# A change to a kernel

A Trainium2 kernel in raw Bass. Each change is traced through the code before it is run; then its result is given, and at the end why.

## The inputs

The reference program's inputs, by name, type and shape:

~~~text
x: float32 [1250, 768]
src: int32 [21250]
dst: int32 [21250]
edge_type_8: int32 [21250]
L0_gnn_W1: float32 [8, 768, 768]
L0_gnn_root1: float32 [768, 768]
L0_gnn_b1: float32 [768]
L0_gnn_W2: float32 [8, 768, 768]
L0_gnn_root2: float32 [768, 768]
L0_gnn_b2: float32 [768]
~~~

## The kernel

This version passes the check below. Parts that the changes do not touch are left out, as marked.

~~~python
import math
from contextlib import ExitStack
from itertools import islice
import concourse.bass as bass
from concourse import mybir
def rgcn_residual_layernorm(nc, x, src, dst, etype, w_all, b1, b2, out):
    f32, f32r, bf16, i32 = mybir.dt.float32, mybir.dt.float32r, mybir.dt.bfloat16, mybir.dt.int32
    f16 = mybir.dt.float16
    ALU, ACT, AX = mybir.AluOpType, mybir.ActivationFunctionType, mybir.AxisListType
    N, D = x.shape
    E = src.shape[0]
    Q = w_all.shape[0]
    R = Q // 2 - 1
    P = 128
    K = D // P
    HALF = D // 2
    T = -(-N // P)
    NT = -(-N // T)
    ROWS = [min(NT, N - t * NT) for t in range(T)]
    LOG_P = P.bit_length() - 1
    EP = max(p for p in range(1, P + 1) if E % p == 0)
    EJ = E // EP
    NB = R * T
    SEG = 2 * T
    MEAN_EDGES = NT * E / N / R
    FULL = int(MEAN_EDGES // P)
    OVER = 2
    BLOCKS = FULL + OVER
    assert FULL == 2 and R == 8
    DIV_SHIFT = 17
    DIV = -(-2 ** DIV_SHIFT // NT)
    assert all(d * DIV >> DIV_SHIFT == d // NT for d in range(N)) and N * DIV < 2 ** 24
    SPILL = -(-E // P)
    SLOTS = BLOCKS * P
    NOWHERE = 1 << 20
    TILES = [FULL] * (R - 2) + [FULL + 1, FULL + OVER]
    PLAIN = FULL * T
    BEHIND = [sum(TILES[:g]) * T for g in range(R + 1)]
    LAYER = BEHIND[R]
    THIRD = R * PLAIN
    OVERS = THIRD + T
    NSPLIT = 4
    EARLY = 3
    SOONER = 6
    NRAW = 5
    NWIDE = NRAW + 2
    AHEAD = 2
    EVEN, PARTS = 112, 2
    assert min(ROWS) > EVEN
    assert PLAIN % NSPLIT == 0 and all(n * T % NRAW == 0 for n in TILES)
    STEPS = 2 * T
    BANKS = 4
    CJ = 10
    CHUNKS = EJ // CJ
    ROOT1 = R - 1
    TABLE_END = R // 2
    TABLE_AT = 2 * STEPS + 10
    assert N < 2048 and TABLE_AT + CHUNKS * 3 // 2 + 1 <= TABLE_END * STEPS
    MEAN1 = R
    ROOT2 = 2 * R
    MEAN2 = Q - 1
    WARM = 12
    EPS = 1e-5
    assert T % 2 == 0 and STEPS % BANKS == 0 and EJ % CJ == 0 and CHUNKS < STEPS and R == 8 and T == 10
    ctx = ExitStack()
    with ctx:
        def sb(name, shape, dt=f32):
            return ctx.enter_context(nc.sbuf_tensor(name, shape, dt))
        def sem(name):
            return ctx.enter_context(nc.semaphore(name))
        y = nc.dram_tensor("y", (R * N, D), f32).ap()
        inv_table = nc.dram_tensor("inv_table", (P * NB, 1), f32).ap()
        table = nc.dram_tensor("spill_table", (P * SPILL, 2), i32).ap()
# ... lines 74 to 77 left out
        w_raw = sb("w_raw", [P, K, HALF])
# ... lines 79 to 94 left out
        before = sb("before", [P, P], bf16)
# ... lines 96 to 114 left out
        def at(name, shape, dt, offset):
            return nc.alloc_sbuf_tensor_at(name, shape, dt, offset=base + offset * 4)
# ... lines 117 to 126 left out
        EF = A0 + max(-(-SEG * EJ * 3 // 16) * 8, CJ * SLOTS)
# ... lines 128 to 133 left out
        KEYED = T * 3 + NB * 2
# ... lines 135 to 141 left out
        prod = ctx.enter_context(nc.psum_tensor("prod", [P, BANKS, 512], f32))
        agg = ctx.enter_context(nc.psum_tensor("agg", [P, 2, 2, 512], f32))
        def block_sums(b):
            return (agg[:, 0, 1, 0:2 * NB], agg[:, 1, 0, 0:2 * NB], agg[:, 1, 1, 0:3 * T],
                    agg[:, 1, 1, P:P + 5 * T])[b]
        def turned(n, hh, t):
            return agg[:, t % 2, hh, 0:HALF] if n == 0 else prod[:, hh, 0:HALF]
# ... lines 149 to 177 left out
        w_loaded = sem("w_loaded")
        first_loaded = sem("first_loaded")
        first_high = sem("first_high")
        w_high_ready = sem("w_high_ready")
        w_low_ready = sem("w_low_ready")
# ... lines 183 to 212 left out
        spill_multiplied = [sem(f"spill_multiplied{l}") for l in range(2)]
        def unit(q, h):
            return 2 * q + h
        def parts_of(t):
            return slice(0, EVEN), slice(EVEN, ROWS[t])
        def behind(g):
            return LAYER * (g // R) + BEHIND[g % R] if isinstance(g, int) else PLAIN * (g - R) + LAYER
        def tiles(g):
            return TILES[g % R] if isinstance(g, int) else FULL
        def folded(g, b):
            return isinstance(g, int) and g % R >= R - 2 and b == tiles(g) - 1
        def scaled(g):
            return isinstance(g, int) and g % R == R - 1
        def first_of(g, t):
            if isinstance(g, int) and g == R - 2:
                return behind(g) + SOONER * TILES[R - 1] + tiles(g) * t
            if isinstance(g, int) and g == R - 1 and t < SOONER:
                return behind(R - 2) + tiles(g) * t
            return behind(g) + tiles(g) * t
        def tile_range(g, t):
            start = first_of(g, t) - behind(g) if isinstance(g, int) else tiles(g) * t
            return range(start, start + tiles(g))
        PAIRED = BEHIND[R - 2]
        def raw_slot(g, i):
            n = behind(g) + i if isinstance(g, int) else LAYER + i
            return n % NWIDE if n < PAIRED else (n - PAIRED) % NRAW
        def loads_of(slot, n):
            return sum(m % NWIDE == slot for m in range(min(n, PAIRED))) + \
                sum((m - PAIRED) % NRAW == slot for m in range(PAIRED, n))
        def loads_before(g, i):
            if isinstance(g, int):
                return loads_of(raw_slot(g, i), behind(g) + i)
            return (g - R) * (PLAIN // NRAW) + loads_of(raw_slot(g, i), LAYER + i)
        def freed_by(g, i):
            if not isinstance(g, int):
                return behind(g) + i - NRAW + 1
            n = behind(g) + i
            return 1 + max([m for m in range(n) if (m % NWIDE if m < PAIRED else (m - PAIRED) % NRAW) == raw_slot(g, i)],
                           default=-1)
        def raw_rows(slot):
            return raw[:, slot, :] if slot < NRAW else x_rows[:, slot - NRAW, :]
        def one_before(g, t):
            if g == R - 2 and t == 0:
                return R - 1, SOONER - 1
            if g == R - 1 and t == 0:
                return R - 3, T - 1
            if g == R - 1 and t == SOONER:
                return R - 2, T - 1
            return (g, t - 1) if t else (g - 1, T - 1)
        def order_of(g, t):
            if isinstance(g, int) and g == R - 2:
                return T * g + SOONER + t
            if isinstance(g, int) and g == R - 1 and t < SOONER:
                return T * (R - 2) + t
            return T * g + t
        def spill_tile(g):
            return SOONER if g < R else 0
        def split_slot(g, i):
            return (i + (behind(g) if isinstance(g, int) else LAYER)) % NSPLIT
        def column_of(r, t, b):
            return (r * T + t) * FULL + b if b < FULL else THIRD + t if isinstance(r, int) and r == 0 else \
                OVERS + t * OVER + b - FULL
        def stored_before(layer, r):
            return layer * (R - 1) + r - 1
        def two_relations(g, r):
            first = 2 if g == 0 else 0
            return lambda s: [("sum", g + n // T, r + n // T, n % T) for n in range(2 * T)
                              if s == first + (STEPS - 1 - first) * n // (2 * T - 1)]
        def pair_of(q):
            return two_relations(2 * (q - TABLE_END), 2 * (q - TABLE_END) + 1)
        def chunks_at(step):
            n = step - TABLE_AT
            return range(n * 2 // 3, min((n + 1) * 2 // 3, CHUNKS)) if n >= 0 else range(0)
        def one_relation(g, r):
            return lambda s: [("sum", g, r, t) for t in range(T) if s == 3 + (STEPS - 4) * t // (T - 1)]
        def sooner_sums(s):
            return [("sum", R - 1, R - 1, t) for t in range(SOONER) if s == 3 + (T - 4) * t // (SOONER - 1)]
        def averaging(g, n):
            def actions(s):
                todo = [("average", g, 0, s - T)] if s >= T else sooner_sums(s) if g < R else []
                if s > T:
                    todo.append(("turn", n, None, s - T - 1))
                return todo
            return actions
        def last_sums(s):
            return [("sum", R - 1, R - 1, t) for t in range(SOONER, T) if s == 4 + 3 * (t - SOONER)]
        def sums_behind(sums, s):
            return sum(len(sums(n)) for n in range(s))
        def completing(s):
            turn = [("turn", 1, None, T - 1)] if s == 0 else [("turn", 2, None, s - T - 1)] if s > T else []
            return last_sums(s) + turn
        def turning_x(s):
            return [("turn", 0, None, s + 2)] if s + 2 < T else []
        def last_turns(s):
            return [("turn", 2, None, T - 1)] if s == 0 else []
        def finishing(s):
            turn = [("turn", 3, None, T - 1)] if s == 0 else []
            return turn + [("sum", 2 * R - 1, R - 1, t) for t in finished(s)]
        SPILL_STEP = (2, 0)
        LEAD = 2
        def last_part(s):
            if s < LEAD:
                return 0, s
            s -= LEAD
            if s < 2 * (T - LEAD):
                return (1, s // 2) if s % 2 == 0 else (0, s // 2 + LEAD)
            return 1, s - (T - LEAD)
        def last_parts(t):
            return [s for s in range(STEPS) if last_part(s)[1] == t]
        def last_pair(t):
            return (prod[:, 2:4, 0:HALF], agg[:, 0, :, 0:HALF], agg[:, 1, :, 0:HALF], prod[:, 0:2, 0:HALF])[t % 4]
        def finished(s):
            return [t for t in range(T) if last_parts(t)[1] == s]
        def banks(shift, turning=False):
            return lambda s: 2 + s % 2 if turning and s >= T else (s + shift) % BANKS
        block = ctx.enter_context(nc.Block())
        @block.sync
        def _(sp):
            def load_unit(q, h):
                u = unit(q, h)
                if not (isinstance(q, int) and u == 0):
                    sp.wait_ge(w_high_ready, u)
                    sp.wait_ge(w_low_ready, u)
                of = ([r - 1 + (r > R // 2) for r in range(1, R)] + [R // 2, R] +
                      list(range(R + 2, 2 * R + 1)) + [R + 1, Q - 1])
                m = of[q] if isinstance(q, int) else q + 1
                w = w_all[bass.ds(m, 1), :, h * HALF:(h + 1) * HALF].rearrange("o (k p) n -> p (o k) n", p=P)
                sp.dma_start(w_raw[:], w).then_inc(w_loaded, 16)
            def store_y(yc, r, s):
                h, t = divmod(s, T)
                sp.wait_ge(y_staged, STEPS * yc + s + 1)
                for rows in parts_of(t):
                    sp.dma_start(y[bass.ds(r * N + t * NT + rows.start, rows.stop - rows.start),
                                   h * HALF:(h + 1) * HALF],
                                 y_stage[rows, s % BANKS, :]).then_inc(y_stored[s % BANKS], 16)
            def relation(q, yc, r):
                for s in range(STEPS):
                    store_y(yc, r, s)
                    if isinstance(q, int) and q == TABLE_END and s == 3:
                        sp.wait_ge(flags_counted, 1)
                        sp.dma_start(inv_table.rearrange("(p k) o -> p (k o)", p=P), inv_count[:])\
                            .then_inc(inv_stored, 16)
                    if s == 8:
                        load_unit(q + 1, 0)
                    if s == 14:
                        load_unit(q + 1, 1)
            def load_x(t):
                if t >= 2:
                    sp.wait_ge(transposed, 2 * (t - 1))
                for rows in parts_of(t):
                    sp.dma_start(x_rows[rows, t % 2, :],
                                 x[t * NT + rows.start:t * NT + rows.stop, :]).then_inc(x_loaded[t % 2], 16)
            first = w_all[0:1, :, 0:HALF].rearrange("o (k p) n -> p (o k) n", p=P)
            sp.dma_start(w_raw[:, 0:K // 2], first[:, 0:K // 2]).then_inc(first_loaded, 16)
            sp.wait_ge(x_cleared, 1)
            load_x(0)
            sp.dma_start(w_raw[:, K // 2:K], first[:, K // 2:K]).then_inc(w_loaded, 16)
            sp.wait_ge(x_cleared, 2)
            load_x(1)
            for n, a in enumerate((dst, etype, src)):
                sp.dma_start(edge_i[:, n, :], a.rearrange("(p j) -> p j", p=EP)).then_inc(keys_loaded, 16)
            load_x(2)
            load_x(3)
            load_unit(0, 1)
            for s in range(STEPS):
                if s + 4 < T:
                    load_x(s + 4)
                store_y(0, 1, s)
                if s == 8:
                    load_unit(1, 0)
                if s == 10:
                    sp.dma_start(bias[:], b1.rearrange("(o n) -> o n", o=1).to_broadcast([P, D]))\
                        .then_inc(bias_loaded, 16)
                if s == 12:
                    sp.wait_ge(consts_set, 1)
                    sp.dma_start(table.rearrange("(p c) w -> p (c w)", p=P),
                                 spilled_edges[:].rearrange("p c w -> p (c w)")).then_inc(table_cleared, 16)
                if s == 14:
                    load_unit(1, 1)
                if s == STEPS - 1:
                    sp.dma_start(y[0:N, :], x).then_inc(x_copied, 16)
            for q in range(1, ROOT1):
                relation(q, q, q + 1)
                if q == TABLE_END:
                    sp.wait_ge(bucket_added, 2 + T)
                    sp.dma_start(bias[:], b2.rearrange("(o n) -> o n", o=1).to_broadcast([P, D]))\
                        .then_inc(bias_loaded, 16)
            load_unit(MEAN1, 0)
            load_unit(MEAN1, 1)
            load_unit(MEAN1 + 1, 0)
            load_unit(MEAN1 + 1, 1)
            for t in range(T):
                sp.wait_ge(relu_done, t + 1)
                for rows in parts_of(t):
                    sp.dma_start(y[t * NT + rows.start:t * NT + rows.stop, :], acc[rows, t, :]).then_inc(h_stored, 16)
            for s in range(STEPS):
                store_y(R - 1, 1, s)
                if s == 8:
                    load_unit(MEAN1 + 2, 0)
                if s == 14:
                    load_unit(MEAN1 + 2, 1)
            with sp.Fori(2, R - 1) as r:
                relation(r + MEAN1, stored_before(1, r), r)
            relation(ROOT2 - 1, stored_before(1, R - 1), R - 1)
            load_unit(MEAN2, 0)
            load_unit(MEAN2, 1)
            for t in range(T):
                sp.wait_ge(*((normed, t + 1) if t < T - 1 else (last_normed, 1)))
                for rows in parts_of(t):
                    sp.dma_start(out[t * NT + rows.start:t * NT + rows.stop, :], acc[rows, t, :])\
                        .then_inc(out_stored, 16)
            sp.wait_ge(out_stored, 16 * PARTS * T)
        @block.gpsimd
        def _(pool):
            steps = [0]
            def link(ins):
                steps[0] += 1
                ins.then_inc(pool_step, 1)
                pool.wait_ge(pool_step, steps[0])
# ... lines 432 to 449 left out
            def wait_y(layer, r):
                for s in range(BANKS):
                    pool.wait_ge(y_stored[s], 16 * PARTS * (STEPS // BANKS) * (stored_before(layer, r) + 1))
            def gather_tile(g, r, t, b, written):
                i = tile_range(g, t)[b]
                at_column = column_of(r, t, b)
                slot = raw_slot(g, i)
                pool.wait_ge(low_ready, NRAW + freed_by(g, i))
                pool.indirect_dma_start(raw_rows(slot), None, y[0:written * N, :],
                                        bass.IndirectOffsetOnAxis(
                                            ap=bucket_index[:, at_column:at_column + 1], axis=0),
                                        bounds_check=row_limit, oob_is_err=False)\
                    .then_inc(raw_loaded[slot], 16)
            def load_scale(i):
                pool.indirect_dma_start(scale[:, i:i + 1], None, inv_table,
                                        bass.IndirectOffsetOnAxis(
                                            ap=scale_index[:].rearrange("p t b -> p (t b)")[:, i:i + 1], axis=0),
                                        bounds_check=inv_limit, oob_is_err=False).then_inc(scale_loaded, 16)
            def gather_relation(g, r, written=R, lookups=None, start=0, stop=T):
                for t in range(start, stop):
                    for b in range(tiles(g)):
                        gather_tile(g, r, t, b, written)
                    if lookups is not None:
                        load_scale(lookups + t)
            def list_spilled():
                pool.wait_ge(table_cleared, 16)
                for j in range(EJ):
                    pool.indirect_dma_start(table, bass.IndirectOffsetOnAxis(ap=position[:, j:j + 1], axis=0),
                                            payload[:, j, :], None,
                                            bounds_check=spill_limit, oob_is_err=False).then_inc(scattered, 16)
                pool.wait_ge(scattered, 16 * EJ)
                pool.dma_start(spilled_edges[:].rearrange("p c w -> p (c w)"),
                               table.rearrange("(p c) w -> p (c w)", p=P)).then_inc(spill_listed, 16)
                pool.wait_ge(spill_listed, 16)
# ... lines 484 to 520 left out
            def load_residual(t):
                pool.dma_start(acc[0:ROWS[t], t, :], x[t * NT:t * NT + ROWS[t], :]).then_inc(residual_loaded[t], 16)
# ... lines 523 to 538 left out
            gather_relation(2 * R - 1, R - 1)
        @block.scalar
        def _(act):
            def high_of_unit(q, h):
                u = unit(q, h)
                act.wait_ge(w_loaded, 16 * (u + 1))
                if not (isinstance(q, int) and q == 0):
                    act.wait_ge(prod_done, T * (u - 1))
                act.activation(w_high[:, h], w_raw[:], ACT.Copy).then_inc(w_high_ready, 1)
            def high_of_tile(g, i, column):
                slot = raw_slot(g, i)
                act.wait_ge(raw_loaded[slot], 16 * (loads_before(g, i) + 1))
                act.wait_ge(tile_used, behind(g) + i + 1)
                if scaled(g):
                    act.wait_ge(scale_loaded, 16 * T * BLOCKS)
                    act.activation(g_high[:, split_slot(g, i), :], raw_rows(slot), ACT.Copy, scale=scale[:, column:column + 1])\
                        .then_inc(high_ready, 1)
                else:
                    act.activation(g_high[:, split_slot(g, i), :], raw_rows(slot), ACT.Copy).then_inc(high_ready, 1)
            def bucket(g, t):
                for b, i in enumerate(tile_range(g, t)):
                    high_of_tile(g, i, tiles(g) * t + b)
            def high_of_turn(n, t):
                for hh in range(2):
                    u = 2 * T * n + 2 * t + hh
                    act.wait_ge(transposed, u + 1)
                    act.activation(h_high[:, 3 * hh:3 * hh + 3, t * P:(t + 1) * P],
                                   turned(n, hh, t).rearrange("p (k n) -> p k n", n=P), ACT.Copy)\
                        .then_inc(h_high_ready, 1)
            def relu(t):
                act.wait_ge(bucket_added, 2 + order_of(R - 1, t) + 1)
                act.wait_ge(root_kept, STEPS + T + t + 1)
                act.activation(acc[:, t, :], acc[:, t, :], ACT.Relu).then_inc(relu_done, 1)
            def average(g, t):
                n = 1 if g < R else 3
                act.wait_ge(tile_used, NSPLIT + first_of(g, t) + tiles(g))
                act.wait_ge(bucket_added, 2 + order_of(g, t))
                if t >= 2:
                    act.wait_ge(transposed, 2 * T * n + 2 * (t - 1))
                act.activation(x_rows[:, t % 2, :].rearrange("p (c n) -> p c n", c=2), agg[:, t % 2, :, 0:HALF],
                               ACT.Copy, scale=inv_count[:, t:t + 1]).then_inc(bucket_added, 1)
            def stage_y(yc, k, s, bank):
                act.wait_ge(prod_done, k + 1)
                if not (isinstance(yc, int) and yc == 0 and s < BANKS):
                    act.wait_ge(y_stored[s % BANKS], 16 * PARTS * ((STEPS // BANKS) * yc + s // BANKS))
                act.activation(y_stage[:, s % BANKS, :], prod[:, bank, 0:HALF], ACT.Copy)\
                    .then_inc(y_staged, 1)
            def matrix(q, yc, bank, actions=lambda s: [], more=True, spilled=None, ahead=False, high_at=1, after=None):
                cut = SPILL_STEP[spilled[0]] if spilled else -1
                order = [(s, a) for s in range(STEPS) for a in actions(s) if a[0] != "turn"]
                ready = n = 0
                for s in range(STEPS):
                    sums = sum(a[0] != "turn" for a in actions(s))
                    turns = [a for a in actions(s) if a[0] == "turn"]
                    n += sums
                    if not ahead or ready == 0:
                        for m in range(ready, n):
                            bucket(order[m][1][1], order[m][1][3])
                        ready = n
                    for _, turn, _, t in turns:
                        if turn == 2:
                            relu(t)
                    if yc is not None:
                        stage_y(yc, STEPS * q + s, s, bank(s))
                    if ahead and sums:
                        last = min(n + 1, len(order))
                        last -= last > n and s <= cut < order[n][0]
                        for m in range(ready, last):
                            bucket(order[m][1][1], order[m][1][3])
                        ready = last
                    for _, turn, _, t in turns:
                        high_of_turn(turn, t)
                    for what, g, _, t in actions(s):
                        if what == "average":
                            average(g, t)
                    if s == high_at:
                        high_of_unit(q, 1)
                    if s == 11 and more:
                        high_of_unit(q + 1, 0)
                    if s == cut:
                        high_spilled(*spilled)
                    if after:
                        after(s)
            def high_spilled(layer, g):
                act.wait_ge(positions_ready, 1)
                n = act.value_load(spill_n[0:1, 0:1], min_val=0, max_val=SPILL)
                with act.If(n > 0):
                    act.wait_ge(tile_used, NSPLIT + first_of(g, spill_tile(g)))
                    with act.Fori(0, n) as i:
                        act.wait_ge(spill_loaded[layer], i * 16 + 16)
                        act.activation(g_high[:, 0, :], raw[:, 0, :], ACT.Copy).then_inc(spill_high[layer], 1)
                        for t in range(T):
                            act.wait_ge(spill_turned[layer], i * T + t + 1)
                            act.activation(g_high[:, 1, :].rearrange("p (c n) -> p c n", c=2),
                                           prod[:, 0:2, 0:HALF], ACT.Copy).then_inc(spill_turned_high[layer], 1)
                act.end_ifs()
            act.wait_ge(first_loaded, 16)
            act.activation(w_high[:, 0, 0:K // 2], w_raw[:, 0:K // 2], ACT.Copy).then_inc(first_high, 1)
            high_of_turn(0, 0)
            act.wait_ge(w_loaded, 16)
            act.activation(w_high[:, 0, K // 2:K], w_raw[:, K // 2:K], ACT.Copy).then_inc(w_high_ready, 1)
            high_of_turn(0, 1)
            matrix(0, 0, banks(0), turning_x)
            matrix(1, 1, banks(0))
            matrix(2, 2, banks(0))
            matrix(3, 3, banks(0))
            for q in range(TABLE_END, ROOT1):
                matrix(q, q, banks(0), pair_of(q))
            matrix(ROOT1, None, None, averaging(R - 2, 1), ahead=True, high_at=4)
            matrix(MEAN1, None, None, completing, spilled=(0, R - 1), ahead=True, high_at=0)
            matrix(MEAN1 + 1, R - 1, banks(2), last_turns)
            with act.Fori(2, R) as r:
                matrix(r + MEAN1, stored_before(1, r), banks(2), one_relation(r + R - 2, None))
            matrix(ROOT2, None, None, averaging(2 * R - 2, 3), ahead=True, high_at=4)
            def deviation(t):
                act.wait_ge(var_ready, t + 1)
                act.activation(std[:, t % 2, 0:1], moments[:, t % 2, 1:2], ACT.Sqrt, bias=eps[:]).then_inc(std_ready, 1)
            def norm(t):
                act.wait_ge(norm_ready, t + 1)
                act.activation(acc[:, t, :], acc[:, t, :], ACT.Identity, bias=shift[:, t % 2, :],
                               scale=std[:, t % 2, 1:2]).then_inc(normed, 1)
            last = 2 * R - 1
            high_of_unit(MEAN2, 1)
            high_of_turn(3, T - 1)
            high_spilled(1, last)
# ... lines 664 to 671 left out
        def _(pe):
            def transpose_half(rows, hh, bank):
                for k in range(3):
                    c = 3 * hh + k
                    mm = pe.transpose(bank[:, k * P:(k + 1) * P], rows[:, c * P:(c + 1) * P], identity[:])
                mm.then_inc(transposed, 1)
            def product(q, h, t, to, open_ended=False):
                n = K * 3
                for k in range(K):
                    for left, right in ((h_high, w_high), (h_high, w_low), (h_low, w_high)):
                        n -= 1
                        mm = pe.matmul(to, left[:, k, t * P:(t + 1) * P], right[:, h, k, :],
                                       start=(k == 0 and left is h_high and right is w_high),
                                       stop=(n == 0 and not open_ended), skip_group_check=open_ended)
                return mm
            def unit_ready(q, h):
                pe.wait_ge(w_high_ready, unit(q, h) + 1)
                pe.wait_ge(w_low_ready, unit(q, h) + 1)
            def last_step(s):
                h, t = last_part(s)
                if t == 0:
                    unit_ready(MEAN2, h)
                if h == 0:
                    pe.wait_ge(h_low_ready, 2 * T * 3 + 2 * t + 2)
# ... lines 696 to 701 left out
                elif h == 0:
                    pe.wait_ge(bucket_added, 2 + T * (2 * R - 1) + t - 3)
                product(MEAN2, h, t, last_pair(t)[:, h, :], open_ended=True).then_inc(prod_done, 1)
            def step(q, s, bank, free):
                h, t = divmod(s, T)
                if t == 0:
                    unit_ready(q, h)
                for wait in free:
                    pe.wait_ge(*wait)
                product(q, h, t, prod[:, bank, 0:HALF]).then_inc(prod_done, 1)
            def bucket(g, t, onto=None):
                par = t % 2
# ... lines 714 to 727 left out
            def sum_rows():
                pe.wait_ge(rows_counted, 1)
                pe.matmul(agg[:, 1, 0, 0:NB], before[0:EP, :], small_bf[0:EP, 1, :], start=True, stop=True)\
                    .then_inc(rows_summed, 1)
            def sum_overs():
                pe.wait_ge(overs_counted, 1)
                pe.matmul(agg[:, 1, 0, 0:T], before[0:EP, :], small_bf[0:EP, 1, 0:T], start=True, stop=True)\
                    .then_inc(overs_summed, 1)
            def sum_flags():
                pe.wait_ge(flags_counted, 1)
                pe.matmul(agg[:, 1, 0, 0:1], before[0:EP, :], small_bf[0:EP, 2, 0:1], start=True, stop=True)
                pe.matmul(agg[:, 1, 1, 0:1], ones[0:EP, :], small_bf[0:EP, 2, 0:1], start=True, stop=True)\
                    .then_inc(flags_summed, 1)
# ... lines 741 to 746 left out
                def sum_bucket(i, key):
                    pe.wait_ge(spill_low[layer], i + 1)
                    pe.wait_ge(spill_hot[layer], i * NB + key + 1)
                    for part in (g_high, g_low):
                        for c in range(2):
                            mm = pe.matmul(agg[:, 0, c, 0:HALF], one_hot[:, 0, 0, :],
                                           part[:, 0, c * HALF:(c + 1) * HALF],
                                           start=part is g_high, stop=part is g_low, skip_group_check=True)
                    mm.then_inc(spill_summed[layer], 1)
# ... lines 756 to 781 left out
            def turn(n, t):
# ... lines 783 to 790 left out
                for hh in range(2):
# ... lines 792 to 798 left out
                    transpose_half(rows, hh, turned(n, hh, t))
            def staged(yc, turning=False):
                def free(s):
                    if isinstance(yc, int) and yc == 0 and s < BANKS:
                        return []
                    return [(y_staged, STEPS * yc + s + 1 - (2 if turning and s >= T else BANKS))]
                return free
            def kept(base, before, n=None, turning=False):
                def free(s):
                    wait = [(h_low_ready, 2 * T * n + 2 * s + 2)] if n is not None and s < T else []
                    if s < 2 and n is not None:
                        return wait + [(before[0], before[1] - 1 + s)]
                    if s < BANKS:
                        return wait + [(h_low_ready, 2 * T * (n + 1))]
                    return wait + [(root_kept, base + s + 1 - (2 if turning and s >= T else BANKS))]
                return free
            def rooted(base, staged_behind):
                return lambda s: [(y_staged, STEPS * staged_behind - BANKS + s + 1) if s < BANKS else
                                  (root_kept, base + s + 1 - (2 if s >= T else BANKS))]
            def table_chunk(c):
                pe.wait_ge(hot_ready, c + 1)
                for j in range(CJ):
                    first, last = c + j == 0, c == CHUNKS - 1 and j == CJ - 1
                    for b in range(BLOCKS):
                        pe.matmul(block_sums(b), slot_hot[:, c % 2, j, b * P:(b + 1) * P],
                                  keyed[:, c % 2, j, 3 * T:KEYED] if b < FULL else
                                  keyed[:, c % 2, j, 0:3 * T] if b == FULL else keyed[:, c % 2, j, 0:5 * T],
                                  start=first and b <= FULL, stop=last, skip_group_check=True)
                    mm = pe.matmul(agg[:, 0, 0, 0:NB], dst_hot[:, c % 2, j, :], key_hot[:, c % 2, j, :],
                                   start=first, stop=last)
                mm.then_inc(chunk_counted, 1)
            def table_chunks(q):
                def after(s):
                    for c in chunks_at(q * STEPS + s):
                        table_chunk(c)
                return after
            def matrix(q, bank, free, actions=lambda s: [], spilled=None, middle=None, after=None):
                for s in range(STEPS):
                    if middle and s == middle[0]:
                        middle[1]()
                    if bank is None:
                        last_step(s)
                    else:
                        step(q, s, bank(s), free(s))
                    if after:
                        after(s)
                    for what, a, _, t in actions(s):
                        if what == "turn":
                            turn(a, t)
                        else:
                            bucket(a, t, last_pair(t) if bank is None else None)
                    if spilled and s == SPILL_STEP[spilled[0]]:
                        sum_spilled(*spilled)
# ... lines 852 to 854 left out
            def warm(n):
                for i in range(n):
                    pe.transpose(prod[:, BANKS - 1, 0:P], identity[:], identity[:])
# ... lines 858 to 879 left out
        def _(dve):
            steps = [0]
            def link(ins):
                steps[0] += 1
                ins.then_inc(dve_step, 1)
                dve.wait_ge(dve_step, steps[0])
            def low_of_unit(u, h=None, part=slice(0, K)):
                dve.wait_ge(w_high_ready, u + 1)
                h = h if h is not None else u % 2
                ins = dve.tensor_tensor(w_low[:, h, part], w_raw[:, part], w_high[:, h, part].bitcast(f32),
                                        ALU.subtract)
                if part.stop == K:
                    ins.then_inc(w_low_ready, 1)
            def low_of_half(u, t, psum):
                k = 3 * (u % 2)
                psum = psum.rearrange("p (k n) -> p k n", n=P)
                high = h_high[:, k:k + 3, t * P:(t + 1) * P].bitcast(f32)
                low = h_low[:, k:k + 3, t * P:(t + 1) * P]
                dve.wait_ge(h_high_ready, u + 1)
                dve.tensor_tensor(low, psum, high, ALU.subtract).then_inc(h_low_ready, 1)
            def keep(k, t, h, bank):
                dve.wait_ge(prod_done, k + 1)
                a = acc[:, t, h * HALF:(h + 1) * HALF]
                dve.tensor_tensor(a, prod[:, bank, 0:HALF], a, ALU.add).then_inc(root_kept, 1)
            def mark(g, r, t):
                par = t % 2
                if not isinstance(g, int):
                    dve.wait_ge(tile_used, NSPLIT + behind(g) + FULL * (t - 1))
                elif (g, t) != (0, 0):
                    dve.wait_ge(tile_used, NSPLIT + first_of(*one_before(g, t)))
                for b in range(tiles(g)):
                    ins = dve.tensor_scalar(one_hot[:, par, b, :], column[:],
                                            dst_local[:, bass.ds(column_of(r, t, b), 1)], None, ALU.is_equal)
                ins.then_inc(one_hot_ready, 1)
# ... lines 914 to 926 left out
            def prepare(g, r, t):
                mark(g, r, t)
                cut_low(g, t)
            def add(g, r, t):
                used = first_of(g, t) if isinstance(g, int) else behind(g) + tiles(g) * t
                dve.wait_ge(tile_used, NSPLIT + used + tiles(g))
                a = acc[:, t, :].rearrange("p (c n) -> p c n", c=2)
                if scaled(g):
                    ins = dve.tensor_tensor(a, agg[:, t % 2, :, 0:HALF] if g < R else last_pair(t), a, ALU.add)
                else:
                    onto = bias[:].rearrange("p (c n) -> p c n", c=2) if isinstance(g, int) and g == 0 else a
                    ins = dve.scalar_tensor_tensor(a, agg[:, t % 2, :, 0:HALF], inv_count[:, bass.ds(r * T + t, 1)],
                                                   onto, ALU.mult, ALU.add)
                ins.then_inc(bucket_added, 1)
            def added(g, t):
                dve.wait_ge(bucket_added, 2 + order_of(g, t) + 1)
            def low_of_turn(n, t):
                for hh in range(2):
                    u = 2 * T * n + 2 * t + hh
                    low_of_half(u, t, turned(n, hh, t))
            def matrix(q, actions, keep_step=None, more=True, spilled=None, after=None,
                       low_at=((2, 0, K), (12, 0, K))):
                cut = SPILL_STEP[spilled[0]] if spilled else -1
                order = [(s, a[1:]) for s in range(STEPS) for a in actions(s) if a[0] != "turn"]
                ready = n = 0
                def prepare_next():
                    prepare(*order[n][1])
                    return n + 1
                for s in range(STEPS):
                    if keep_step and not spilled and s == max(0, order[0][0] - EARLY):
                        ready = prepare_next()
                    if keep_step:
                        keep_step(s)
                    for what, *a in actions(s):
                        if what == "turn":
                            low_of_turn(a[0], a[2])
                            continue
                        ahead = n + 1 < len(order) and not (s <= cut < order[n + 1][0])
                        for m in range(ready, n + 1 + ahead):
                            prepare(*order[m][1])
                        ready = n + 1 + ahead
                        n += 1
                        if what == "sum":
                            if keep_step:
                                dve.wait_ge(root_kept, (STEPS if q == MEAN1 else 0) + s + 1)
                            add(*a)
                    for at, first, stop in low_at:
                        if s == at and s < T:
                            low_of_unit(unit(q, 1), 1, slice(first, stop))
                        elif s == at and more:
                            low_of_unit(unit(q + 1, 0), 0, slice(first, stop))
                    if s == cut:
                        add_spilled(*spilled)
                        ready = prepare_next()
                    if after:
                        after(s)
            def add_spilled(layer, g):
                n = dve.value_load(spill_n[0:1, 0:1], min_val=0, max_val=SPILL)
                def shift_and_sum(i, key):
                    dve.wait_ge(spill_shifted[layer], i * (NB + 1) + key + 1)
                    dve.tensor_scalar(one_hot[:, 0, 0, :], column[:], spill_gid[:], None,
                                      ALU.is_equal).then_inc(spill_hot[layer], 1)
                    dve.wait_ge(spill_hot[layer], i * NB + key + 1)
                    dve.tensor_scalar(spill_gid[:], spill_gid[:], float(-P), None, ALU.add)\
                        .then_inc(spill_shifted[layer], 1)
                    dve.wait_ge(spill_summed[layer], i * NB + key + 1)
# ... lines 993 to 1045 left out
            INT = [edge_i[:, n, :] for n in range(4)]
# ... lines 1047 to 1058 left out
            PIECE = NB // 5
            def find_keys(b):
                link(dve.tensor_tensor(is_key[:, b:b + PIECE, :], key_bf[:].unsqueeze(1).to_broadcast([EP, PIECE, EJ]),
                                       small_bf[0:EP, 0, b:b + PIECE].unsqueeze(2).to_broadcast([EP, PIECE, EJ]),
                                       ALU.is_equal))
            def count_keys(b):
                link(dve.tensor_reduce(small[0:EP, 0, b:b + PIECE], is_key[:, b:b + PIECE, :], axis=AX.X, op=ALU.add))
# ... lines 1066 to 1091 left out
            def sum_ranks(out, keys=SEG):
                first = ranks[:, 0:keys, :]
                while keys > 5:
                    keys //= 2
                    link(dve.tensor_tensor(first[:, 0:keys], first[:, 0:keys], first[:, keys:2 * keys], ALU.add))
                link(dve.tensor_tensor(first[:, 0:2], first[:, 0:2], first[:, 2:4], ALU.add))
                link(dve.tensor_tensor(first[:, 0], first[:, 0], first[:, 1], ALU.add))
                link(dve.tensor_tensor(out, first[:, 0], first[:, 4], ALU.add))
# ... lines 1100 to 1224 left out
            SP = [spill_i[:, n, :] for n in range(4)]
# ... lines 1226 to 1237 left out
            def keep_root1(s):
                dve.wait_ge(bucket_added, 2 + T * (R - 2) + sums_behind(sooner_sums, min(s, T)))
                keep(STEPS * ROOT1 + s, s % T, s // T, banks(0, True)(s))
            in_parts = ((4, 0, K // 2), (7, K // 2, K), (13, 0, K // 2), (16, K // 2, K))
            for q in range(TABLE_END, ROOT1):
                matrix(q, pair_of(q), low_at=in_parts)
            matrix(ROOT1, averaging(R - 2, 1), keep_root1, low_at=in_parts)
            def keep_mean1(s):
                dve.wait_ge(bucket_added, 2 + T * (R - 1) + SOONER + sums_behind(last_sums, s))
                keep(STEPS * MEAN1 + s, s % T, s // T, banks(2, True)(s))
            matrix(MEAN1, completing, keep_mean1, spilled=(0, R - 1), low_at=((1, 0, K), (13, 0, K // 2), (16, K // 2, K)))
            matrix(MEAN1 + 1, last_turns)
            dve.wait_ge(x_biased, T)
            with dve.Fori(2, R) as r:
                matrix(r + MEAN1, one_relation(r + R - 2, r - 1), low_at=((5, 0, K), (12, 0, K)))
            def keep_root2(s):
                dve.wait_ge(bucket_added, 2 + T * (2 * R - 2))
                keep(STEPS * ROOT2 + s, s % T, s // T, banks(2, True)(s))
            matrix(ROOT2, averaging(2 * R - 2, 3), keep_root2, low_at=in_parts)
            def scale_of(t):
                dve.wait_ge(std_ready, t + 1)
                link(dve.reciprocal(std[:, t % 2, 1:2], std[:, t % 2, 0:1]))
                dve.tensor_scalar(shift[:, t % 2, :], moments[:, t % 2, 0:1], std[:, t % 2, 1:2], -1.0,
                                  ALU.mult, ALU.mult).then_inc(norm_ready, 1)
            def moments_of(t):
                dve.wait_ge(bucket_added, 2 + T * (2 * R - 1) + t + 1)
                dve.bn_stats(stats[:, t % 2, 0, :], acc[:, t, 0:HALF])
                link(dve.bn_stats(stats[:, t % 2, 1, :], acc[:, t, HALF:D]))
                dve.bn_aggr(moments[:, t % 2, :], stats[:, t % 2].rearrange("p c s -> p (c s)")).then_inc(var_ready, 1)
            last = 2 * R - 1
            low_of_unit(unit(MEAN2, 1), 1)
            low_of_turn(3, T - 1)
            add_spilled(1, last)
# ... lines 1271 to 1285 left out
def kernel(x, src, dst, edge_type_8, L0_gnn_W1, L0_gnn_root1, L0_gnn_b1, L0_gnn_W2, L0_gnn_root2, L0_gnn_b2):
    import numpy as np
    import concourse.bacc as bacc
    from concourse.bass_utils import run_bass_kernel_spmd
    W1, W2 = np.asarray(L0_gnn_W1), np.asarray(L0_gnn_W2)
    half = W1.shape[0] // 2
    w_all = np.concatenate([W1[1:half + 1], np.asarray(L0_gnn_root1)[None], W1[half + 1:], W1[:1],
                            np.asarray(L0_gnn_root2)[None], W2[1:], W2[:1]])
    arrays = {"x": x, "src": src, "dst": dst, "etype": edge_type_8, "w_all": w_all, "b1": L0_gnn_b1, "b2": L0_gnn_b2}
    arrays = {f"in_{k}": np.ascontiguousarray(v) for k, v in arrays.items()}
    nc = bacc.Bacc("TRN2", target_bir_lowering=False, num_devices=1)
    args = [nc.dram_tensor(k, v.shape, mybir.dt.from_np(v.dtype), kind="ExternalInput").ap()
            for k, v in arrays.items()]
    out = nc.dram_tensor("out", x.shape, mybir.dt.float32, kind="ExternalOutput").ap()
# ... lines 1300 to 1303 left out
~~~

## The check

Each version is built for the chip and then run in the instruction-level simulator with its race detector on. The run must end, and the outputs must be finite and agree with the reference within bounds. A version can fail by a data race, a semaphore race, a deadlock, NaN or inf, wrong values, a read of memory that it has not written, or a refusal by the build. The simulator fills memory that was never written with NaN and refuses most reads of bytes that still belong to an earlier tile.

## Change 1, to the kernel above

~~~diff
--- before.py
+++ after.py
@@ -325,19 +325,20 @@
             return [t for t in range(T) if last_parts(t)[1] == s]
         def banks(shift, turning=False):
             return lambda s: 2 + s % 2 if turning and s >= T else (s + shift) % BANKS
+        def weights_of(q, h):
+            of = ([r - 1 + (r > R // 2) for r in range(1, R)] + [R // 2, R] +
+                  list(range(R + 2, 2 * R + 1)) + [R + 1, Q - 1])
+            m = of[q] if isinstance(q, int) else q + 1
+            return w_all[bass.ds(m, 1), :, h * HALF:(h + 1) * HALF].rearrange("o (k p) n -> p (o k) n", p=P)
         block = ctx.enter_context(nc.Block())
         @block.sync
         def _(sp):
             def load_unit(q, h):
                 u = unit(q, h)
-                if not (isinstance(q, int) and u == 0):
+                if u > 0:
                     sp.wait_ge(w_high_ready, u)
                     sp.wait_ge(w_low_ready, u)
-                of = ([r - 1 + (r > R // 2) for r in range(1, R)] + [R // 2, R] +
-                      list(range(R + 2, 2 * R + 1)) + [R + 1, Q - 1])
-                m = of[q] if isinstance(q, int) else q + 1
-                w = w_all[bass.ds(m, 1), :, h * HALF:(h + 1) * HALF].rearrange("o (k p) n -> p (o k) n", p=P)
-                sp.dma_start(w_raw[:], w).then_inc(w_loaded, 16)
+                sp.dma_start(w_raw[:], weights_of(q, h)).then_inc(w_loaded, 16)
             def store_y(yc, r, s):
                 h, t = divmod(s, T)
                 sp.wait_ge(y_staged, STEPS * yc + s + 1)
@@ -352,10 +353,6 @@
                         sp.wait_ge(flags_counted, 1)
                         sp.dma_start(inv_table.rearrange("(p k) o -> p (k o)", p=P), inv_count[:])\
                             .then_inc(inv_stored, 16)
-                    if s == 8:
-                        load_unit(q + 1, 0)
-                    if s == 14:
-                        load_unit(q + 1, 1)
             def load_x(t):
                 if t >= 2:
                     sp.wait_ge(transposed, 2 * (t - 1))
@@ -397,25 +394,15 @@
                     sp.wait_ge(bucket_added, 2 + T)
                     sp.dma_start(bias[:], b2.rearrange("(o n) -> o n", o=1).to_broadcast([P, D]))\
                         .then_inc(bias_loaded, 16)
-            load_unit(MEAN1, 0)
-            load_unit(MEAN1, 1)
-            load_unit(MEAN1 + 1, 0)
-            load_unit(MEAN1 + 1, 1)
             for t in range(T):
                 sp.wait_ge(relu_done, t + 1)
                 for rows in parts_of(t):
                     sp.dma_start(y[t * NT + rows.start:t * NT + rows.stop, :], acc[rows, t, :]).then_inc(h_stored, 16)
             for s in range(STEPS):
                 store_y(R - 1, 1, s)
-                if s == 8:
-                    load_unit(MEAN1 + 2, 0)
-                if s == 14:
-                    load_unit(MEAN1 + 2, 1)
             with sp.Fori(2, R - 1) as r:
                 relation(r + MEAN1, stored_before(1, r), r)
             relation(ROOT2 - 1, stored_before(1, R - 1), R - 1)
-            load_unit(MEAN2, 0)
-            load_unit(MEAN2, 1)
             for t in range(T):
                 sp.wait_ge(*((normed, t + 1) if t < T - 1 else (last_normed, 1)))
                 for rows in parts_of(t):
@@ -545,6 +532,11 @@
                 if not (isinstance(q, int) and q == 0):
                     act.wait_ge(prod_done, T * (u - 1))
                 act.activation(w_high[:, h], w_raw[:], ACT.Copy).then_inc(w_high_ready, 1)
+            def load_unit(q, h):
+                u = unit(q, h)
+                act.wait_ge(w_high_ready, u)
+                act.wait_ge(w_low_ready, u)
+                act.dma_start(w_raw[:], weights_of(q, h)).then_inc(w_loaded, 16)
             def high_of_tile(g, i, column):
                 slot = raw_slot(g, i)
                 act.wait_ge(raw_loaded[slot], 16 * (loads_before(g, i) + 1))
@@ -583,7 +575,7 @@
                     act.wait_ge(y_stored[s % BANKS], 16 * PARTS * ((STEPS // BANKS) * yc + s // BANKS))
                 act.activation(y_stage[:, s % BANKS, :], prod[:, bank, 0:HALF], ACT.Copy)\
                     .then_inc(y_staged, 1)
-            def matrix(q, yc, bank, actions=lambda s: [], more=True, spilled=None, ahead=False, high_at=1, after=None):
+            def matrix(q, yc, bank, actions=lambda s: [], more=True, spilled=None, ahead=False, high_at=1, load_at=(8, 14)):
                 cut = SPILL_STEP[spilled[0]] if spilled else -1
                 order = [(s, a) for s in range(STEPS) for a in actions(s) if a[0] != "turn"]
                 ready = n = 0
@@ -617,8 +609,8 @@
                         high_of_unit(q + 1, 0)
                     if s == cut:
                         high_spilled(*spilled)
-                    if after:
-                        after(s)
+                    if s in load_at:
+                        load_unit(q + 1, load_at.index(s))
             def high_spilled(layer, g):
                 act.wait_ge(positions_ready, 1)
                 n = act.value_load(spill_n[0:1, 0:1], min_val=0, max_val=SPILL)
@@ -638,18 +630,18 @@
             act.wait_ge(w_loaded, 16)
             act.activation(w_high[:, 0, K // 2:K], w_raw[:, K // 2:K], ACT.Copy).then_inc(w_high_ready, 1)
             high_of_turn(0, 1)
-            matrix(0, 0, banks(0), turning_x)
-            matrix(1, 1, banks(0))
-            matrix(2, 2, banks(0))
-            matrix(3, 3, banks(0))
+            matrix(0, 0, banks(0), turning_x, load_at=())
+            matrix(1, 1, banks(0), load_at=(9, 17))
+            matrix(2, 2, banks(0), load_at=(8, 16))
+            matrix(3, 3, banks(0), load_at=(10, 17))
             for q in range(TABLE_END, ROOT1):
-                matrix(q, q, banks(0), pair_of(q))
-            matrix(ROOT1, None, None, averaging(R - 2, 1), ahead=True, high_at=4)
-            matrix(MEAN1, None, None, completing, spilled=(0, R - 1), ahead=True, high_at=0)
+                matrix(q, q, banks(0), pair_of(q), load_at=(8, 17))
+            matrix(ROOT1, None, None, averaging(R - 2, 1), ahead=True, high_at=4, load_at=(8, 17))
+            matrix(MEAN1, None, None, completing, spilled=(0, R - 1), ahead=True, high_at=0, load_at=(8, 17))
             matrix(MEAN1 + 1, R - 1, banks(2), last_turns)
             with act.Fori(2, R) as r:
                 matrix(r + MEAN1, stored_before(1, r), banks(2), one_relation(r + R - 2, None))
-            matrix(ROOT2, None, None, averaging(2 * R - 2, 3), ahead=True, high_at=4)
+            matrix(ROOT2, None, None, averaging(2 * R - 2, 3), ahead=True, high_at=4, load_at=(8, 17))
             def deviation(t):
                 act.wait_ge(var_ready, t + 1)
                 act.activation(std[:, t % 2, 0:1], moments[:, t % 2, 1:2], ACT.Sqrt, bias=eps[:]).then_inc(std_ready, 1)
~~~

### Trace

1. The hunks in order.
 - Shared scope: new helper `weights_of(q, h)`, which picks row `m` of `w_all`.
 - sp `load_unit`: the guard becomes `if u > 0`, and the source comes from `weights_of`.
 - sp `relation`: loses the loads of unit `q + 1` at s = 8 and 14.
 - sp tail: loses the loads of MEAN1, MEAN1+1, MEAN1+2 and MEAN2.
 - act: gains `load_unit`, which waits on `w_high_ready` and `w_low_ready`, writes `w_raw`, and increments `w_loaded` by 16.
 - act `matrix`: `after` is replaced by `load_at=(8, 14)`, which calls `load_unit(q + 1, ...)`.
 - act calls: they pass various `load_at` values. The `Fori(2, R)` call and MEAN1+1 keep the default.

2. Is every unit loaded once, in order? R = 8, so ROOT1 = 7, MEAN1 = 8, ROOT2 = 16, Q = 18, MEAN2 = 17. sp still loads (0,0), (0,1), (1,0) and (1,1). `matrix(0, ..., load_at=())` loads nothing. Matrices 1, 2 and 3 load units 2, 3 and 4. Matrices 4 to 6 load 5 to 7, ROOT1 loads 8, MEAN1 loads 9, and MEAN1+1 loads 10. The loop has r = 2..7 and q = 10..15, loading 11..16. ROOT2 loads 17. Nothing is missing or doubled in the printed calls. Act's lines 664 to 671 are left out; they follow an explicit `high_of_unit(MEAN2, 1)`, and nothing is guessed about them.

3. Can the shared `w_loaded` be met by the wrong DMA now that two queues increment it? The first act load is (2,0), u = 4. It waits `w_high_ready >= 4` and `w_low_ready >= 4`. High of unit 3 itself waited `w_loaded >= 64`, so all sp loads had landed. Each later load waits on the high of the previous unit, which waited for that unit's full increment. Only one load is ever in flight, so the counts are unambiguous.

4. Does the new load overwrite `w_raw` while it is being read? After the start-up reads of unit 0, its readers are `high_of_unit` on act and `low_of_unit` on dve. Act issues the activation earlier on its own queue, and in addition `act.wait_ge(w_high_ready, u)` waits for its completion. `act.wait_ge(w_low_ready, u)` covers the dve reader, whose increment sits on the part with `part.stop == K`. Those are the waits the removed sp calls had. The buffer is safe.

5. Can act block on a dve step that needs a later act step? Take the loop, `load_at` (8, 14), dve `low_at=((5, 0, K), (12, 0, K))`. The sums are at s = 3, 4, 6, 8, 10, 11, 13, 15, 17, 19. At dve s = 4 the tile for s = 6 is prepared ahead; act has made its high at 6, before 8, so low of (q,1) at dve step 5 is reachable. At dve s = 11 the tile of s = 13 is prepared; act has done it before 14, so low at step 12 is reachable.

6. The same question for q = 5 and 6: sums fall on every step, dve finishes low parts at 7 and 16, and act loads at 8 and 17. dve step 7 needs the high of the tile of step 8, and act calls `bucket` before the load in step 8. Step 16 needs the tile of 17, again bucketed before the load. For q = 4 the sums near there are at 7, 8, 16 and 17, with the same result.

7. ROOT1 and ROOT2 use `averaging`, loading at 8 and 17. dve step 7 completes low of (q,1), whose high is at act step 4. dve step 16 needs the turn of t = 5 and the tile of t = 7; act issues both by step 16. MEAN1: low at dve step 1, high at act step 0; the second low ends at 16, with turn t = 5 from act step 16. MEAN1+1: low at 2 and 12, loads at 8 and 14. No cycle shows. The dve calls for q = 1..3 are left out, so loads at 9/17, 8/16 and 10/17 cannot be fully matched.

8. Legality: a plain DRAM to SBUF DMA from the scalar queue is hardware DGE, and SP and ACT are both allowed to issue it, as the Trainium skill's DMA page on SWDGE and HWDGE states. `if u > 0` is only evaluated with integers, since sp now calls only (0,1), (1,0) and (1,1). In the act loop `u` is only passed to waits.

9. Which row does each load fetch? `of` is seven entries 0,1,2,3,5,6,7 for q = 0..6, then 4 and 8 for q = 7 and 8, then 10..16 for q = 9..15, then 9 and 17 for q = 16 and 17. The alternative for a register q is `m = of[q] if isinstance(q, int) else q + 1`. For q = 11 it gives 12, and `of[11]` = 12. For q = 15 it gives 16, and `of[15]` = 16. For q = 16 it gives 17, but `of[16]` = R + 1 = 9.

10. Is unit 16 now fetched with a register? Before, sp ran `sp.Fori(2, R - 1)`, r = 2..6, whose last load was q = 15. Unit 16 came from the separate call `relation(ROOT2 - 1, ...)`, with an integer, so row 9. Now act runs `act.Fori(2, R)`, r = 2..7. On the last trip, r = 7, matrix index 15, `load_unit(q + 1, ...)` passes a register expression worth 16. Both halves fetch `w_all[bass.ds(17, 1)]`.

11. What do the rows hold? `w_all` is W1[1:5] in 0..3, root1 in 4, W1[5:] in 5..7, W1[0] in 8, root2 in 9, W2[1:] in 10..16, W2[0] in 17. Row 17 is in bounds and finite. ROOT2 should multiply h by `L0_gnn_root2`; it multiplies by W2[0] instead. `keep_root2` adds that product into `acc` for every tile, both halves. No other printed call loads row 9. Layer normalisation does not cancel a different matrix product, so every output row is altered.

12. Ranking: the printed schedule shows no race or cycle, and the waits around `w_raw` hold. The row error is certain on every schedule and finite. The forecast is that the run ends and the comparison with the reference fails, because the second layer's root term uses the wrong weight.

Verdict before the run: it gives wrong values (chance of passing: 3 in 100).

### Result

The version deadlocked.

~~~text
DeadlockException: Deadlock detected!
simulate(): machine quiescent with 8 timeline(s) still parked — deadlock:
  Core 0: ACT waits for DVE, DVE waits for ACT.
  The program has branches, so an instruction said to be still to come may never run.
  Core 0: ACT is stuck at I-3999 (DMACopy, kernel.py:539): w_low_ready (Sem134) is 33 and must be >= 34. DVE I-15155 (TensorTensor, kernel.py:881) would add 1, but comes 5 instructions after I-15146, where DVE is stuck; 2 more instructions would add to it.
  Core 0: DVE is stuck at I-15146 (TensorTensor, kernel.py:917): high_ready (Sem149) is 310 and must be >= 311. ACT I-4002 (Activation, kernel.py:549) would add 1, but comes 2 instructions after I-3999, where ACT is stuck; 69 more instructions would add to it.
  Core 0: PL is stuck at I-2047 (DMACopy, kernel.py:445): low_ready (Sem150) is 315 and must be >= 316. DVE I-15146 (TensorTensor, kernel.py:917) would add 1, but DVE is stuck at it; 69 more instructions would add to it.
  Core 0: PE is stuck at I-11500 (EventSemaphore, just before kernel.py:675): w_low_ready (Sem134) is 33 and must be >= 34. DVE I-15155 (TensorTensor, kernel.py:881) would add 1, but comes 5 instructions after I-15146, where DVE is stuck; 2 more instructions would add to it.
  Core 0: SP is stuck at I-1002 (DMACopy, kernel.py:409): normed (Sem167) is 0 and must be >= 1. ACT I-4282 (Activation, kernel.py:650) would add 1, but comes 156 instructions after I-3999, where ACT is stuck; 8 more instructions would add to it.
~~~

## Trying a fix

ACT's `w_low_ready >= 34` belongs to `load_unit(17, 0)`, called by `matrix(ROOT2, ...)` at s = 8. The 34th increment is the low of unit 33, which DVE finishes at its step 7. For g = 14, `averaging` has no sums before s = 10, so DVE runs `prepare_next()` at step 10 - EARLY = 7, ahead of that low part. It waits for `high_ready` 311, tile 310 + 1, because `behind(14)` = 190 + 120. ACT makes that tile only at s = 10. `load_at=(8, 17)` therefore closes the cycle. The first load must follow the bucket of step 10 and precede `high_of_unit` at 11. Separately, steps 10 and 11 hold: on the loop's last trip a register 16 selects row 17 instead of 9, so that trip needs integers.

~~~diff
--- before.py
+++ after.py
@@ -640,7 +640,8 @@
             matrix(MEAN1, None, None, completing, spilled=(0, R - 1), ahead=True, high_at=0, load_at=(8, 17))
             matrix(MEAN1 + 1, R - 1, banks(2), last_turns)
-            with act.Fori(2, R) as r:
+            with act.Fori(2, R - 1) as r:
                 matrix(r + MEAN1, stored_before(1, r), banks(2), one_relation(r + R - 2, None))
-            matrix(ROOT2, None, None, averaging(2 * R - 2, 3), ahead=True, high_at=4, load_at=(8, 17))
+            matrix(ROOT2 - 1, stored_before(1, R - 1), banks(2), one_relation(2 * R - 3, None))
+            matrix(ROOT2, None, None, averaging(2 * R - 2, 3), ahead=True, high_at=4, load_at=(10, 17))
             def deviation(t):
                 act.wait_ge(var_ready, t + 1)
~~~

At s = 10 ACT has made tile 310 before it waits for the low of unit 33, so DVE can leave step 7; the load still precedes its reader at 11. The unrolled trip, q = 15 and g = 13, gives the same slots and counts as the register forms: 100 more tiles are 20 more loads per slot and leave `split_slot` unchanged. It fetches row 9 for unit 16. The remaining risk is a late race around the last loads or in left-out lines. Chance of passing: 90 in 100.

The patched version passed the check.

The run confirms both edits together; neither ran alone, and the patched version was not run on a chip. The cycle is cured, not quieted. Given up: the load now stands one step before its reader at 11. The cause's "must follow the bucket of step 10" is too strong: finishing the low part before DVE's early preparation would also break the cycle. `weights_of` still maps a register 16 to row 17.

## Why change 1 failed

The cycle rests on the code's waits plus in-order issue. The Trainium skill's DMA page says that a DMA's semaphore wait happens on the issuing sequencer, so a load parked on ACT's queue holds back each later ACT instruction. In the starting kernel SP issued these loads, so ACT could reach step 10 while the load waited. A chip would hang likewise.

The trace in hindsight. Step 7 went wrong: "ROOT1 and ROOT2 use `averaging`, loading at 8 and 17. dve step 7 completes low of (q,1)". It treated the two calls as alike and never visited the `EARLY` block. For ROOT1, `sooner_sums` starts at step 3, so the early preparation falls at step 0. For ROOT2, `sooner_sums(s) if g < R else []` leaves nothing before step 10, which moves the preparation to step 7. These lines are printed. The wait for `high_ready` itself stands in `cut_low`, which is left out; the message shows it. Step 7's "No cycle shows" and step 12's claim that the printed schedule shows no cycle are therefore false, and so is the forecast that the run ends.

The row fault of steps 9 to 11 follows from the code, but no run showed it: the deadlock came before any comparison. The patched version does not have it: its loop ends at r = 6, and `matrix(ROOT2 - 1, ...)` passes an integer, so `of[16]` = 9.

To carry over. When a load moves onto a different engine's queue, check each call separately: whatever its wait needs must not stand behind another engine's wait for work that the first engine issues after the load. Include look-ahead preparation whose step depends on the action list.
